# A change to a kernel

A Trainium2 kernel in Tile. Each change is traced through the code before it is run; then its result is given, and at the end why.

## The inputs

The reference program's inputs, by name, type and shape:

~~~text
L0_attn_x: float32 [4, 2048, 256]
L0_attn_weight_qkv: float32 [256, 768]
L0_attn_out_w: float32 [256, 256]
L0_attn_out_b: float32 [256]
L0_ffn_W_r: float32 [256, 256]
L0_ffn_W_k: float32 [256, 256]
L0_ffn_W_v: float32 [256, 256]
L0_ffn_mu_r: float32 [256]
L0_ffn_mu_k: float32 [256]
~~~

## The kernel

This version passes the check below.

~~~python
import concourse.bass as bass
import concourse.tile as tile
from concourse import mybir
from concourse.masks import make_identity
F32 = mybir.dt.float32
F32R = mybir.dt.float32r
F16 = mybir.dt.float16
I32 = mybir.dt.int32
AF = mybir.ActivationFunctionType
ALU = mybir.AluOpType
AX = mybir.AxisListType
B, N, D = 4, 2048, 256
P = 128
NCH = N // 512
QB = 256
NBLK = N // QB
KT = N // P
EPS = 1e-5
PSC = 32768.0
WSC = 2.0 ** 14
HSC = 2.0 ** 10
KSC = 2.0 ** -53
TSC = 2.0 ** -8
HEAD_BLOCKS = 3
HEAD = """
wl/wk/act aL@0 pw/4/c aL@1 aL@2 wl/wq/sync aS@0 aS@1 wlo/wk/1/act gX/wk wl/wv/sync pw/4/e
wlo/wq/0/act pw/8/a aV@1 aS@2 pw/4/f gX/wq aL@3 gM/0 aS@3 gT aL@4 aL@5 aV@3 wlo/wv/2/act aP@1
wl/ow/sync aN@0/act wl/w_k/sync gY aN@1/pool aS@4 aS@5 aM@1/act pw/8/b aM@0/act aP@3 aL@6 aV@5
aD@0/pool aL@7 aN@2/act wl/w_v/sync gB aU@0/01 aN@3/act gP gM/1 aM@3/dve aS@6 aD@1/pool aS@7
aM@2/act gH/0 gL/0 aP@5 aN@4/act aV@7 pw/4/g aD@2/pool pw/4/h aU@0/2 gH/1 gL/1 tM@0/0 aM@4/act
aU@2/01 aD@3/pool aN@5/dve tH@0/0 aM@5/dve tM@0/1 aD@4/dve tH@0/1 vM aD@5/dve aP@7 aN@6/dve aU@2/2
aM@6/dve aN@7/act aM@7/act tL@0/0 tL@0/1 aD@7/dve tM@1/0 aL@10 aU@4 tH@1/0 aD@6/pool aS@10
sM@0/0/0/0 xX/w_v aU@6 tM@1/1 sM@0/0/0/1 tH@1/1 sM@0/0/1/0 wl/w_r/sync sM@0/0/1/1 xX/w_k vW
sM@0/1/0/0/z sM@0/1/0/1/z ld@1 tL@1/0 sX@0/0/0 wc ld@0 sM@0/1/1/0 sM@0/1/1/1 gE tL@1/1 sX@0/0/1
sB@0/0 xX/w_r xX/w_o sE@0/0/0 sX@0/1/0 sH@0/0/0 sL@0/0/0 sM@1/0/1/0 aP@10 xX/mu sE@0/0/1 sH@0/0/1
sM@1/0/1/1 xT sX@0/1/1 sM@1/0/0/0 sM@1/0/0/1 sB@0/1 aL@9 sE@0/1/1 aL@11 aL@8 sL@0/0/1 tM@2 sX@1/0/1
xY sH@0/1/1 sE@0/1/0 sL@0/1/1 sH@0/1/0 sX@1/0/0 sB@1/0 tH@2 pw/8/d tM@3 sL@0/1/0 sM@1/1/0/0 sE@1/0/0
sM@1/1/0/1 sT@0/0/0 sM@1/1/1/0 aS@11 aN@10/act tL@2 sE@1/0/1 aS@8 sH@1/0/1 sH@1/0/0 aS@9 sX@1/1/0
sM@1/1/1/1 tH@3 sX@1/1/1 sT@0/0/1 sT@0/1/0 xB sB@1/1 aM@10/pool pv@0/0/8 sL@1/0/1 sL@1/0/0 sE@1/1/1
xP aP@8 sT@0/1/1 sE@1/1/0 aP@11 sT@1/0/1 ws/w_r sM@2/0/0 sH@1/1/0 sH@1/1/1 sM@2/0/1 aN@8/pool
sX@2/0/0 sL@1/1/0 sX@2/0/1 sT@1/0/0 sB@2/0 dn@0 aM@8/pool sT@1/1/0 pv@0/8/16 ws/w_k ws/w_v sM@2/1/0
sL@1/1/1 aL@13 sM@2/1/1 sE@2/0/0 ws/w_o aP@9 sT@1/1/1 zH@0 zL@0 sE@2/0/1 sH@2/0/1 sH@2/0/0 pj@0
aD@10/dve aD@8/dve sX@2/1/0 aN@9/act sL@2/0/1 sX@2/1/1 aT@8 aM@9/act sL@2/0/0 aT@10 sB@2/1 pv@1/0/8
y@0 bS@0 aN@11/dve aL@12 sE@2/1/0 aD@9/pool aM@11/dve sT@2/0/1 bP@0 sH@2/1/0 bN@0/act/act tL@3
sL@2/1/0 sE@2/1/1 bA@0/dve cS@0 sT@2/1/0 sH@2/1/1 aD@11/pool cP@0 sT@2/0/0 aT@9 sL@2/1/1 ld@2
sT@2/1/1 pv@1/8/16
"""
LOOP = """
sM@0/0/0 yy@-5 sM@0/0/1 aS@9 zH@-2 dS@-5 hF@-3/act/act zL@-2 dP@-5 sX@0/0/1 kM@-4 pj@-2 dn@-2
pv@-1/0/8 sX@0/0/0 sB@0/0 hN@-3/act/act y@-2 tM@1 aP@9 sM@0/1/0 dN@-5/act/act sM@0/1/1 aN@9/pool
hX@-3/pool kR@-4 dA@-5/pool aT@8 bS@-2 hC@-3 kA@-4 sE@0/0/0 sE@0/0/1 bP@-2 sH@0/0/0 sH@0/0/1 hT@-3
sL@0/0/0 bN@-2/act/act rM@-4 hO@-3/dve sL@0/0/1 tH@1 aL@11 pv@-1/8/16 hD@-3/pool ld@0 sT@0/0/1
aM@9/pool uH@-4 sX@0/1/0 sX@0/1/1 rT@-4 bA@-2/pool sB@0/1 sE@0/1/0 mk@-3 kH@-3 sH@0/1/0 cS@-2
uL@-4/pool sE@0/1/1 oM@-4 sH@0/1/1 tL@1 sL@0/1/0 sT@0/0/0 mr@-3 sL@0/1/1 st@-5 kL@-3/pool sT@0/1/0
rH@-3 rL@-3/pool sT@0/1/1 aD@9/pool cP@-2
"""
TAIL_BLOCKS = 5
TAIL = """
yy@T10 zH@T7 tM@T4 tH@T4 tL@T4 sM@T5/0/1 sM@T5/0/0 zL@T7 pj@T7 kM@T9 tM@T3 dn@T7 hF@T8/act/pool
sX@T5/0/1 sX@T5/0/0 hN@T8/pool/pool sB@T5/0 y@T7 dS@T10 dn@T6 hX@T8/pool sE@T5/0/0 sE@T5/0/1
sH@T5/0/1 sM@T5/1/0 sX@T5/1/0 sH@T5/0/0 sL@T5/0/0 hT@T8 tH@T3 sM@T5/1/1 hC@T8 sL@T5/0/1 sX@T5/1/1
pv@T6/0/8 sB@T5/1 sM@T4/0/0 sT@T5/0/0 hO@T8/pool hD@T8/dve tL@T3 bS@T7 rM@T9 sE@T5/1/0 kR@T9
sM@T4/0/1 bP@T7 sE@T5/1/1 mr@T8 sH@T5/1/0 sX@T4/0/0 bN@T7/act/pool kA@T9 uH@T9/dve sT@T5/0/1
pv@T6/8/16 sL@T5/1/0 sM@T4/1/1 sH@T5/1/1 mk@T8 sX@T4/0/1 rT@T9 sB@T4/0 sL@T5/1/1 rH@T8/dve bA@T7/dve
sE@T4/0/1 uL@T9/dve cS@T7 zH@T6 kH@T8/dve sM@T4/1/0 cP@T7 sT@T5/1/1 dP@T10 kL@T8/pool zL@T6
sE@T4/0/0 sX@T4/1/1 sH@T4/0/1 sX@T4/1/0 pj@T6 hC@T7 y@T6 sL@T4/0/1 kM@T8 sB@T4/1 bS@T6
dN@T10/act/pool sT@T5/1/0 kR@T8 sH@T4/0/0 kA@T8 oM@T9 hF@T7/pool/pool hN@T7/act/act bP@T6 sT@T4/0/1
hX@T7/pool yy@T9 pv@T5/0/8 dS@T9 sE@T4/1/1 sM@T3/0/1 hT@T7 hO@T7/pool bN@T6/dve/act sE@T4/1/0
rL@T8/dve bA@T6/dve tM@T2 sH@T4/1/1 sL@T4/0/0 hD@T7/pool tH@T2 cS@T6 sX@T3/0/1 tL@T2 mk@T7 sH@T4/1/0
sL@T4/1/1 kH@T7/act sM@T3/0/0 pv@T5/8/16 cP@T6 hF@T6/act/dve hN@T6/act/act rM@T8 sT@T4/0/0 kL@T7/dve
hX@T6/pool sX@T3/0/0 hC@T6 wR/w_v/dve dn@T5 zH@T5 uH@T8/act sB@T3/0 zL@T5 hT@T6 uL@T8/dve sT@T4/1/1
kM@T7 pj@T5 rT@T8 sE@T3/0/0 dP@T9 sL@T4/1/0 mr@T7 y@T5 hO@T6/dve sE@T3/0/1 bS@T5 dN@T9/dve/pool
rH@T7/dve sM@T3/1/0 kR@T7 hC@T5 dA@T10/dve ld@T5 rL@T7/dve hD@T6/pool oM@T8 sT@T4/1/0 sM@T3/1/1
sX@T3/1/0 bP@T5 pv@T4/0/8 pv@T4/8/16 bN@T5/act/act sH@T3/0/0 wR/w_k/pool sM@T2/0/1 sX@T3/1/1
bA@T5/pool sL@T3/0/0 sH@T3/0/1 cS@T5 sT@T3/0/0 yy@T8 sB@T3/1 mk@T6 kA@T7 cP@T5 sM@T2/0/0 sE@T3/1/1
sL@T3/0/1 rM@T7 uH@T7/act sH@T3/1/1 sE@T3/1/0 zH@T4 uL@T7/dve sL@T3/1/1 sH@T3/1/0 hN@T5/dve/pool
hF@T5/act/act sT@T3/0/1 mr@T6 dS@T8 hX@T5/pool sX@T2/0/1 kH@T6/act zL@T4 sX@T2/0/0 st@T10 rT@T7
dP@T8 kL@T6/pool oM@T7 kM@T6 sM@T2/1/0 sB@T2/0 dA@T9/dve hT@T5 sE@T2/0/1 sL@T3/1/0 yy@T7 sE@T2/0/0
rH@T6/act dn@T4 sH@T2/0/1 hO@T5/dve rL@T6/pool dS@T7 sH@T2/0/0 pj@T4 y@T4 hD@T5/pool sM@T2/1/1 ld@T4
st@T9 sT@T3/1/1 dP@T7 tM@T1 sL@T2/0/1 kR@T6 bS@T4 mr@T5 sT@T3/1/0 pv@T3/0/8 tH@T1 bP@T4 sX@T2/1/1
sX@T2/1/0 kA@T6 sB@T2/1 pv@T3/8/16 sL@T2/0/0 tL@T1 dN@T7/act/pool bN@T4/pool/act sE@T2/1/0
dA@T7/pool sH@T2/1/0 sM@T1/0/0 mk@T5 kH@T5/pool bA@T4/dve cS@T4 dn@T3 sE@T2/1/1 sT@T2/0/0 sM@T1/0/1
kL@T5/pool sT@T2/0/1 rM@T6 cP@T4 kM@T5 zH@T3 hN@T4/act/dve sH@T2/1/1 zL@T3 sL@T2/1/0 hF@T4/act/act
ld@T1 sL@T2/1/1 rT@T6 sX@T1/0/0 sX@T1/0/1 hX@T4/pool rH@T5/pool sB@T1/0 uH@T6/pool sE@T1/0/1
sT@T2/1/0 pj@T3 kR@T5 sH@T1/0/1 uL@T6/pool rL@T5/pool sE@T1/0/0 dN@T8/act/pool y@T3/01/q sM@T1/1/1
bM@T3 hT@T4 hC@T4 wR/w_o/dve oM@T6 kA@T5 sM@T1/1/0 sT@T2/1/1 st@T7 dn@T2 sH@T1/0/0 sX@T1/1/1 yy@T6
rM@T5 hO@T4/pool bQ@T3 hD@T4/dve bR@T3 pv@T2/0/8 ld@T3 sL@T1/0/0 mk@T4 sX@T1/1/0 sB@T1/1
bN@T3/act/pool pv@T2/8/16 sT@T1/0/0 kH@T4/pool dA@T8/dve bA@T3/dve sE@T1/1/0 sL@T1/0/1 sT@T1/0/1
sH@T1/1/0 st@T8 rT@T5 uH@T5/act cS@T3 sE@T1/1/1 dS@T6 cP@T3 mr@T4 dP@T6 hC@T3 kL@T4/pool sL@T1/1/0
hN@T3/act/act hV@T3 sT@T1/1/0 uL@T5/dve rH@T4/act wR/w_r/pool sH@T1/1/1 oM@T5 hW@T3/dve ld@T2 zH@T2
zL@T2 yy@T5/01/q sL@T1/1/1 rL@T4/dve dM@T5 pj@T2 hD@T3/pool kM@T4 mA@T3/r y@T2/01/q bM@T2 pv@T1/0/8
bQ@T2 mB@T3/r/pool mA@T3/k kR@T4 kA@T4 bR@T2 bN@T2/act/pool bA@T2/dve rH@T3/act dQ@T5 cS@T2
sT@T1/1/1 dN@T6/dve/pool mB@T3/k/pool kH@T3/dve uH@T4/pool pv@T1/8/16/0 pv@T1/8/16/1 uL@T4/dve cP@T2
rL@T3/dve zC@T1/0 zC@T1/1 dR@T5 hN@T2/act/act pf@T1/1 dn@T1 dA@T6/dve pf@T1/0 y@T1/0 hV@T2 y@T1/1
hC@T2 bS@T1/0/q dN@T5/act/pool bS@T1/1/q kL@T3/pool hW@T2/act hD@T2/pool rM@T4 rT@T4 st@T6 bY@T1/0
mA@T2/r mk@T2 bP@T1/0/q kH@T2/act bX@T1/0 bP@T1/1/q oM@T4 kM@T3 bY@T1/1 rM@T3 hC@T1 kL@T2/pool
yy@T4/01/q dM@T4 kM@T2 kR@T3 dQ@T4 cS@T1/0/q bX@T1/1 kA@T3 cS@T1/1/q cP@T1/0/q uH@T3/act hQ@T1/0
rT@T3 mB@T2/r/pool cP@T1/1/q hV@T1/0 uL@T3/dve hQ@T1/1 kR@T2 hV@T1/1 dA@T5/dve rH@T2/act hW@T1/act
oM@T3 kA@T2 rL@T2/dve dR@T4 uH@T2/act dN@T4/act/act yy@T3/01/q hD@T1/pool uL@T2/dve mk@T1 dA@T4/dve
rM@T2 st@T5 oM@T2 rT@T2 dM@T3 mr@T1 kf@T1 yy@T2 rf@T1 dQ@T3 dR@T3 st@T4 kR@T1 dS@T2 kA@T1 of@T1/1
rT@T1 of@T1/0 dN@T3/dve/dve dP@T2 dA@T3/dve dN@T2/pool/act st@T3 dA@T2/pool st@T2 yy@T1/1 dS@T1/1/q
dP@T1/1/q yy@T1/0 dY@T1/1 dS@T1/0/q dP@T1/0/q dX@T1/1 st@T1/1 dY@T1/0 dX@T1/0 st@T1/0
"""
def build(tc, x, wqT, wkT, wvT, owT, out_b, w_rT, w_kT, w_vT, mu_r, mu_k, out):
    nc = tc.nc
    NG = B * NBLK
    cp = tc.alloc_tile_pool(name="cp", bufs=1)
    pool = tc.alloc_tile_pool(name="mp", bufs=1)
    ps_s = tc.alloc_tile_pool(name="ps_s", bufs=2, space=bass.MemoryType.PSUM)
    ps_z = tc.alloc_tile_pool(name="ps_z", bufs=1, space=bass.MemoryType.PSUM)
    ps_m = tc.alloc_tile_pool(name="ps_m", bufs=2, space=bass.MemoryType.PSUM)
    bufs_of = {"xa": 8, "x": 6, "y": 2, "h": 2, "y4": 2, "H": 4, "L": 4, "p": 2, "hl": 3, "PT": 2, "X": 9, "XT": 9,
               "tH": 2, "tL": 2, "hT": 2}
    small = {"st": 2, "den": 3, "mx": 3, "bb": 3, "rd": 2, "ds": 2}
    def new(shape, dt, tag, name):
        n = bufs_of.get(tag) or small.get(tag.rstrip("0123456789")) or (6 if shape[-1] < 8 else 1)
        return pool.tile(shape, dt, tag=tag, name=f"{name}_", bufs=n)
    def bank(name, pool=ps_s, tag="s"):
        return pool.tile([P, 2, 512], F32, tag=tag, name=f"{name}_")
    def new_m(name, g=None, shape=(P, 2, QB)):
        if g == NG - 1:
            return bank(name)[:, :, 0:QB]
        return ps_m.tile(list(shape), F32, tag="m", name=f"{name}_")
    ident = cp.tile([P, P], F32, name="ident")
    nhalf = cp.tile([P, P], F32, name="nhalf")
    bias_bc = cp.tile([P, D], F32, name="bias_bc")
    mus = cp.tile([P, 4], F32, name="mus")
    mu_ks, mu_rs = mus[:, 0:2], mus[:, 2:4]
    GH = cp.tile([P, 2, D], F16, name="GH")
    GL = cp.tile([P, 2, D], F16, name="GL")
    esc = cp.tile([P, 1], F32, name="esc")
    nesc = cp.tile([P, 1], F32, name="nesc")
    ones = cp.tile([8, P], F32, name="ones")
    sm = cp.tile([P, 8], F32, name="sm")
    mx5 = cp.tile([P, 5], F32, name="mx5")
    m51 = cp.tile([8, 8], F32, name="m51")
    two = cp.tile([P, 3, 5], F32, name="two")
    sc = cp.tile([P, 8], F32, name="sc")
    WP = {k: (cp.tile([P, 2, D], F16, name=k + "H"), cp.tile([P, 2, D], F16, name=k + "L"))
          for k in ("w_o", "w_r", "w_k", "w_v")}
    ops, T, X, XT = {}, {}, {}, {}
    def op(f):
        ops[f.__name__] = f
        return f
    def copy(e, dst, src):
        if e == "act":
            nc.scalar.copy(dst, src)
        else:
            eng(e).tensor_copy(dst, src)
    def eng(e):
        return {"dve": nc.vector, "pool": nc.gpsimd, "sync": nc.sync, "act": nc.scalar}[e]
    def mm_group(out_ap, pairs):
        for i, (l, r) in enumerate(pairs):
            nc.tensor.matmul(out_ap, l, r, start=(i == 0), stop=(i == len(pairs) - 1))
    def three(a, b):
        return ((a[0], b[0]), (a[0], b[1]), (a[1], b[0]))
    def rows(t, g):
        b, q = divmod(g, NBLK)
        return t[b, q * QB:(q + 1) * QB, :].rearrange("(j p) d -> p j d", p=P)
    def blk(tag, g):
        if (tag, g) not in T:
            T[tag, g] = new([P, 2, QB], F32, "xa" if g == NG - 1 and tag in ("mk", "mr", "ka") else tag, f"{tag}{g}")
        return T[tag, g]
    def cut(js):
        return slice(int(js[0]), int(js[-1]) + 1)
    def first(key, *made):
        if key not in T:
            T[key] = tuple(new(sh, F32, tag, f"{tag}{key[0]}{key[1]}") for tag, sh in made)
        return T[key]
    def stats(k, src, g, js="01", nm=True):
        st, mv, ve = first(("s" + k, g), ("st", [P, 2, 6]), ("mv", [P, 2, 2]), ("ve", [P, 2, 2]))
        for j in map(int, js):
            nc.vector.bn_stats(st[:, j, :], src[:, j, :])
        for j in map(int, js):
            nc.vector.bn_aggr(mv[:, j, :], st[:, j, :])
        if k == "c":
            nc.vector.tensor_scalar(ve[:, 0, cut(js)], mv[:, cut(js), 1], EPS, hs2, ALU.add, ALU.mult)
        else:
            nc.vector.tensor_scalar(ve[:, 0, cut(js)], mv[:, cut(js), 1], epsd if k == "d" else EPS, None, ALU.add)
        if nm:
            nc.vector.tensor_scalar(ve[:, 1, cut(js)], mv[:, cut(js), 0], -1.0, None, ALU.mult)
    def power(k, g, js="01", with_nm=True):
        ve = T["s" + k, g][2]
        rs, nm = first(("rn" + k, g), ("rs", [P, 2]), ("nm", [P, 2]))
        nc.gpsimd.tensor_tensor(rs[:, cut(js)], ve[:, 0, cut(js)], nhalf[:, cut(js)], ALU.pow)
        if with_nm:
            nc.gpsimd.tensor_tensor(nm[:, cut(js)], ve[:, 1, cut(js)], rs[:, cut(js)], ALU.mult)
    def sums(k, g):
        return first(("q" + k, g), ("sq", [P, 2]), ("mq", [P, 2]), ("vq", [P, 2]))
    def mean(k, g):
        nc.gpsimd.tensor_scalar(sums(k, g)[1], sums(k, g)[0], -1.0 / D, None, ALU.mult)
    def squares(k, src, g):
        junk = new([P, D], F16, "junk", f"junk{k}{g}")
        for j in range(2):
            nc.scalar.activation(junk, src[:, j, :], AF.Square, bias=sums(k, g)[1][:, j:j + 1],
                                 accum_out=sums(k, g)[2][:, j:j + 1])
    def power_q(k, g):
        sq, mq, vq = sums(k, g)
        rs, nm = first(("rn" + k, g), ("rs", [P, 2]), ("nm", [P, 2]))
        if k == "d":
            nc.gpsimd.tensor_scalar(vq, vq, 1.0 / D, epsd, ALU.mult, ALU.add)
        else:
            nc.gpsimd.tensor_scalar(vq, vq, 1.0 / D, EPS, ALU.mult, ALU.add)
        nc.gpsimd.tensor_tensor(rs, vq, nhalf[:, 0:2], ALU.pow)
        nc.gpsimd.tensor_tensor(nm, mq, rs, ALU.mult)
    def center(k, t, g, js):
        for j in map(int, js):
            nc.vector.tensor_scalar(t[:, j, :], t[:, j, :], T["s" + k, g][1][:, j, 0:1], None, ALU.subtract)
    def add_scaled(k, t, g, js):
        for j in map(int, js):
            x = T["x", g][:, j, :]
            nc.vector.scalar_tensor_tensor(x, t[:, j, :], T["rn" + k, g][0][:, j:j + 1], x, ALU.mult, ALU.add)
    def stats2(g):
        c, o = divmod(g, 2)
        st, mv, ve = first(("sA", c), ("pst", [P, 4, 6]), ("pmv", [P, 4, 2]), ("pve", [P, 2, 4]))
        for j in range(2):
            nc.vector.bn_stats(st[:, 2 * o + j, :], T["xa", g][:, j, :])
        for j in range(2):
            nc.vector.bn_aggr(mv[:, 2 * o + j, :], st[:, 2 * o + j, :])
    def power2(g):
        ve = T["sA", g // 2][2]
        rs, nm = first(("rnA", g // 2), ("prs", [P, 4]), ("pnm", [P, 4]))
        nc.gpsimd.tensor_tensor(rs, ve[:, 0, :], nhalf[:, 0:4], ALU.pow)
        nc.gpsimd.tensor_tensor(nm, ve[:, 1, :], rs, ALU.mult)
    def norm(e, dst, src, k, g, j):
        if k == "a" and g < NBLK:
            rs, nm = T["rnA", g // 2]
            j += 2 * (g % 2)
        else:
            rs, nm = T["rn" + k, g]
        if e == "act":
            nc.scalar.activation(dst, src, AF.Identity, bias=nm[:, j:j + 1], scale=rs[:, j:j + 1])
        else:
            eng(e).tensor_scalar(dst, src, rs[:, j:j + 1], nm[:, j:j + 1], ALU.mult, ALU.add)
    def split(k, g, e, src, dst):
        eng(e).tensor_tensor(dst[1], src, dst[0], ALU.subtract)
    def pair(k, g):
        T[k, g] = new([P, 2, QB], F16, "H", f"H{k}{g}"), new([P, 2, QB], F16, "L", f"L{k}{g}")
        return T[k, g]
    R = {}
    def half(M, g, tag):
        c = g // 2
        if c not in M:
            if c < NCH:
                R[tag, c] = new([P, 3, 4, P], F16, tag, f"{tag}{c}")
                M[c] = R[tag, c].rearrange("p a j d -> p j a d")
            else:
                M[c] = new([P, 4, 3, P], F16, tag, f"{tag}{c}")
        return M[c][:, 2 * (g % 2):2 * (g % 2) + 2]
    @op
    def aL(g, q="sync"):
        eng(q).dma_start(out=blk("xa", g), in_=rows(x, g))
    @op
    def aS(g):
        if g < NBLK:
            stats2(g)
        else:
            stats("a", T["xa", g], g)
    @op
    def aP(g):
        if g < NBLK:
            power2(g)
        else:
            power("a", g)
    @op
    def aN(g, e):
        Xh = half(X, g, "X")
        for j in range(2):
            norm(e, Xh[:, j, 0:2, :], T["xa", g][:, j, :].rearrange("p (a d) -> p a d", a=2), "a", g, j)
    @op
    def aM(g, e):
        assert g // 2 in X
        for j in range(2):
            xh = T["xa", g][:, j, P:D]
            norm(e, xh, xh, "a", g, j)
    @op
    def aD(g, e):
        Xh = half(X, g, "X")
        eng(e).tensor_tensor(Xh[:, :, 2, :], T["xa", g][:, :, P:D], Xh[:, :, 1, :], ALU.subtract)
    @op
    def aT(g):
        nc.sync.dma_start_transpose(out=half(XT, g, "XT").rearrange("p j a t -> p (j a) t"),
                                    in_=half(X, g, "X").rearrange("p j a d -> p (j a d)"))
    @op
    def aV(g):
        st, mv, ve = T["sA", g // 2]
        nc.vector.tensor_scalar(ve[:, 0, :], mv[:, :, 1], EPS, None, ALU.add)
        nc.vector.tensor_scalar(ve[:, 1, :], mv[:, :, 0], -1.0, None, ALU.mult)
    @op
    def aU(g, a="012"):
        half(XT, g, "XT"), half(X, g, "X")
        nc.sync.dma_start_transpose(out=R["XT", g // 2][:, cut(a)].rearrange("p a j t -> p (a j) t"),
                                    in_=R["X", g // 2][:, cut(a)].rearrange("p a j d -> p (a j d)"))
    @op
    def tM(g, ms="01"):
        js = slice(2 * (g % 2), 2 * (g % 2) + 2)
        xl, xhH, xhL = (XT[g // 2][:, js, a, :] for a in range(3))
        if ("tps", g) not in T:
            T["tps", g] = new_m(f"tps{g}")
        ps = T["tps", g]
        for m in map(int, ms):
            ms = slice(m * P, (m + 1) * P)
            mm_group(ps[:, m, :], [(GH[:, 0, ms], xl), (GL[:, 0, ms], xl), (GH[:, 1, ms], xhH),
                                   (GL[:, 1, ms], xhH), (GH[:, 1, ms], xhL)])
    @op
    def tH(g, ms="01"):
        if ("tH", g) not in T:
            T["tH", g] = new([P, 2, QB], F16, "tH", f"tH{g}")
        nc.scalar.activation(T["tH", g][:, cut(ms)], T["tps", g][:, cut(ms)], AF.Copy, scale=TSC)
    @op
    def tL(g, ms="01"):
        if ("tL", g) not in T:
            T["tL", g] = new([P, 2, QB], F16, "tL", f"tL{g}")
        m = cut(ms)
        nc.vector.scalar_tensor_tensor(T["tL", g][:, m], T["tps", g][:, m], TSC, T["tH", g][:, m], ALU.mult,
                                       ALU.subtract)
    @op
    def sM(g, i, h, ks="01", ps="s"):
        i, h = int(i), int(h)
        first(("den", g), ("den", [P, 2, 2]))
        first(("mx", g, i), ("mx", [P, 2]))
        if ("PT", g) not in T:
            T["PT", g] = new([P, 2, KT, QB], F16, "PT", f"PT{g}")
        if ("s", g, i, h) not in T:
            T["s", g, i, h] = (ps_s if ps == "s" else ps_z).tile([P, 2, 512], F32, tag=ps, name=f"s{g}_{i}_{h}")
        s = T["s", g, i, h]
        th, tl = T["tH", g], T["tL", g]
        qs = slice(i * P, (i + 1) * P)
        for k in map(int, ks):
            xl, xhH, xhL = (XT[(g // NBLK) * NCH + 2 * h + k][:, :, a, :] for a in range(3))
            mm_group(s[:, k, :], [(th[:, 0, qs], xl), (tl[:, 0, qs], xl), (th[:, 1, qs], xhH),
                                  (tl[:, 1, qs], xhH), (th[:, 1, qs], xhL)])
    @op
    def sX(g, i, h):
        i, h = int(i), int(h)
        nc.vector.tensor_reduce(T["mx", g, i][0][:, h:h + 1], T["s", g, i, h], AX.XY, ALU.max)
    @op
    def sB(g, i):
        i = int(i)
        mx, = T.pop(("mx", g, i))
        T["bb", g, i] = bb = new([P, 1], F32, "bb", f"bb{g}_{i}")
        nc.vector.tensor_scalar(bb, mx[:, 0:1], mx[:, 1:2], nesc, ALU.max, ALU.mult)
    @op
    def sE(g, i, h):
        i, h = int(i), int(h)
        T["p", g, i, h] = p = new([P, 1024], F32, "p", f"p{g}_{i}_{h}")
        nc.scalar.activation(p, T.pop(("s", g, i, h)).rearrange("p a q -> p (a q)"), AF.Exp, bias=T["bb", g, i],
                             scale=esc, accum_out=T["den", g][0][:, i, h:h + 1])
    @op
    def sH(g, i, h):
        i, h = int(i), int(h)
        T["hl", g, i, h] = hl = new([P, 2, 1024], F16, "hl", f"hl{g}_{i}_{h}")
        nc.scalar.activation(hl[:, 0, :], T["p", g, i, h], AF.Copy, scale=PSC)
    @op
    def sL(g, i, h):
        i, h = int(i), int(h)
        hl = T["hl", g, i, h]
        nc.vector.scalar_tensor_tensor(hl[:, 1, :], T.pop(("p", g, i, h)), PSC, hl[:, 0, :], ALU.mult, ALU.subtract)
    @op
    def sT(g, i, h):
        i, h = int(i), int(h)
        nc.sync.dma_start_transpose(out=T["PT", g][:, h, :, i * P:(i + 1) * P],
                                    in_=T.pop(("hl", g, i, h)).rearrange("p a k -> p (a k)"))
    @op
    def pv(g, k0, k1, cs="01"):
        if ("z", g) not in T:
            T["z", g] = bank(f"z{g}", ps_z, "z")
            T["z", g, 0], T["z", g, 1] = T["z", g][:, 0, 0:QB], T["z", g][:, 1, 0:QB]
            if g == NG - 1:
                T["z", g, 1] = bank(f"z1{g}")[:, 0, 0:QB]
        PT = T["PT", g]
        for kt in range(int(k0), int(k1)):
            xl, xhH, xhL = (X[(g // NBLK) * NCH + kt // 4][:, kt % 4, a, :] for a in range(3))
            pH, pL = PT[:, kt // 8, kt % 8, :], PT[:, kt // 8, 8 + kt % 8, :]
            for c in cs:
                prs = ((xhH, pH), (xhH, pL), (xhL, pH)) if c == "1" else ((xl, pH), (xl, pL))
                for n, (a, p) in enumerate(prs):
                    nc.tensor.matmul(T["z", g, int(c)], a, p, start=(kt == 0 and n == 0),
                                     stop=(kt == KT - 1 and n == len(prs) - 1))
    def tok_mm(name, A, W, g, js="01"):
        if (name, g) not in T:
            T[name, g] = new_m(f"{name}{g}", g)
        ps = T[name, g]
        for j in map(int, js):
            ts = slice(j * P, (j + 1) * P)
            mm_group(ps[:, j, :], [(a[:, c, ts], w[:, c, :]) for c in range(2) for a, w in three(A, W)])
    @op
    def ld(g):
        nc.sync.dma_start(out=blk("x", g), in_=rows(x, g))
    @op
    def zH(g, cs="01"):
        if ("zp", g) not in T:
            pair("zp", g)
        nc.scalar.activation(T["zp", g][0][:, cut(cs), :], T["z", g][:, cut(cs), 0:QB], AF.Copy, scale=1.0 / PSC)
    @op
    def zL(g, cs="01"):
        H, L = T["zp", g]
        nc.vector.scalar_tensor_tensor(L[:, cut(cs), :], T["z", g][:, cut(cs), 0:QB], 1.0 / PSC, H[:, cut(cs), :],
                                       ALU.mult, ALU.subtract)
    @op
    def pj(g, js="01"):
        tok_mm("op", T["zp", g], WP["w_o"], g, js)
    @op
    def dn(g):
        d, = T.pop(("den", g))
        ds, T["rd", g] = new([P, 2], F32, "ds", f"ds{g}"), new([P, 2], F32, "rd", f"rd{g}")
        nc.vector.tensor_tensor(ds, d[:, :, 0], d[:, :, 1], ALU.add)
        nc.vector.tensor_scalar(ds, ds, sig["w_o"], None, ALU.mult)
        nc.vector.reciprocal(T["rd", g], ds)
    @op
    def y(g, js="01", q=""):
        t, rd = blk("y", g), T["rd", g]
        for j in map(int, js):
            ps = T["op", g, j] if g == NG - 1 else T["op", g][:, j, :]
            nc.vector.scalar_tensor_tensor(t[:, j, :], ps, rd[:, j:j + 1], bias_bc, ALU.mult, ALU.add,
                                           **({"accum_out": sums("b", g)[0][:, j:j + 1]} if q else {}))
    @op
    def bM(g):
        mean("b", g)
    @op
    def bQ(g):
        squares("b", T["y", g], g)
    @op
    def bR(g):
        power_q("b", g)
    @op
    def bS(g, js="01", q=""):
        stats("b", T["y", g], g, js, not q)
    @op
    def bP(g, js="01", q=""):
        power("b", g, js, not q)
    @op
    def bY(g, js="01"):
        center("b", T["y", g], g, js)
    @op
    def bX(g, js="01"):
        add_scaled("b", T["y", g], g, js)
    def norms(k, dst, src, g, es, js):
        for j in map(int, js):
            norm(es[j], dst[:, j, :], src[:, j, :], k, g, j)
    @op
    def bN(g, e0, e1, js="01"):
        norms("b", T["y", g], T["y", g], g, (e0, e1), js)
    @op
    def bA(g, e, js="01"):
        xs = T["x", g][:, cut(js), :]
        eng(e).tensor_tensor(xs, xs, T["y", g][:, cut(js), :], ALU.add)
    @op
    def cS(g, js="01", q=""):
        stats("c", T["x", g], g, js, not q)
    @op
    def cP(g, js="01", q=""):
        power("c", g, js, not q)
    @op
    def hQ(g, js="01"):
        for j in map(int, js):
            nc.vector.tensor_scalar(blk("h", g)[:, j, :], T["x", g][:, j, :], T["sc", g][1][:, j, 0:1],
                                    T["rnc", g][0][:, j:j + 1], ALU.subtract, ALU.mult)
    @op
    def hN(g, e0, e1, js="01"):
        norms("c", blk("h", g), T["x", g], g, (e0, e1), js)
    @op
    def hF(g, e0, e1, js="01"):
        if ("hh", g) not in T:
            T["hh", g] = new([P, 2, 2, D], F16, "hh", f"hh{g}")
        norms("c", T["hh", g][:, :, 0, :], T["x", g], g, (e0, e1), js)
    @op
    def hX(g, e):
        hh = T["hh", g]
        eng(e).tensor_tensor(hh[:, :, 1, :], T["h", g], hh[:, :, 0, :], ALU.subtract)
    @op
    def hT(g):
        T["ht", g] = new([P, 2, 2, 2, P], F16, "ht", f"ht{g}")
        nc.sync.dma_start_transpose(out=T["ht", g].rearrange("p j a c t -> p (j a c) t"),
                                    in_=T.pop(("hh", g)).rearrange("p j a d -> p (j a d)"))
    @op
    def hO(g, e):
        t = T.pop(("ht", g))
        out_ = T["hT", g][:, :, 1:QB + 1].rearrange("p c (j t) -> p j c t", j=2)
        eng(e).tensor_tensor(out_, t[:, :, 0], t[:, :, 1], ALU.add)
    @op
    def hV(g, js="01"):
        if ("ht", g) not in T:
            T["ht", g] = new_m(f"ht{g}", g)
        for c in range(2):
            for j in map(int, js):
                nc.tensor.transpose(T["ht", g][:, c, j * P:(j + 1) * P], T["h", g][:, j, c * P:(c + 1) * P], ident)
    @op
    def hC(g):
        T["hT", g] = t = new([P, 2, QB + 1], F32, "hT", f"hT{g}")
        if g % NBLK == 0:
            nc.gpsimd.memset(t[:, :, 0:1], 0.0)
        else:
            nc.gpsimd.tensor_copy(t[:, :, 0:1], T["hT", g - 1][:, :, QB:QB + 1])
    @op
    def hW(g, e="act"):
        copy(e, T["hT", g][:, :, 1:QB + 1], T["ht", g])
    @op
    def hD(g, e):
        t = T["hT", g]
        eng(e).tensor_tensor(blk("dd", g), t[:, :, 1:QB + 1], t[:, :, 0:QB], ALU.subtract)
    def mix(k, mu, g):
        t, m = T["hT", g], blk(k, g)
        for c in range(2):
            nc.vector.scalar_tensor_tensor(m[:, c, :], T["dd", g][:, c, :], mu[:, c:c + 1], t[:, c, 0:QB],
                                           ALU.mult, ALU.add)
    @op
    def mk(g):
        mix("mk", mu_ks, g)
    @op
    def mr(g):
        mix("mr", mu_rs, g)
    @op
    def mA(g, k):
        m, mu = blk("m" + k, g), {"k": mu_ks, "r": mu_rs}[k]
        for c in range(2):
            nc.scalar.activation(m[:, c, :], T["dd", g][:, c, :], AF.Copy, scale=mu[:, c:c + 1])
    @op
    def mB(g, k, e):
        m = blk("m" + k, g)
        eng(e).tensor_tensor(m, m, T["hT", g][:, :, 0:QB], ALU.add)
    @op
    def kH(g, e="act"):
        copy(e, pair("kp", g)[0], T["mk", g])
    @op
    def rH(g, e="act"):
        copy(e, pair("rp", g)[0], T["mr", g])
    @op
    def kL(g, e):
        split("k", g, e, T["mk", g], T["kp", g])
    @op
    def rL(g, e):
        split("r", g, e, T["mr", g], T["rp", g])
    @op
    def kM(g):
        T["k", g] = ps = new_m(f"k{g}", g)
        for m in range(2):
            ms = slice(m * P, (m + 1) * P)
            mm_group(ps[:, m, :], [(w[:, c, ms], a[:, c, :]) for c in range(2)
                                   for w, a in three(WP["w_k"], T["kp", g])])
    @op
    def kR(g):
        nc.scalar.activation(blk("ka", g), T["k", g], AF.Relu, scale=KSC)
    @op
    def kA(g):
        ka = T["ka", g]
        nc.vector.scalar_tensor_tensor(ka, T["k", g], 0.0, ka, ALU.max, ALU.mult)
    @op
    def uH(g, e="act"):
        copy(e, pair("up", g)[0], T["ka", g])
    @op
    def uL(g, e="dve"):
        split("u", g, e, T["ka", g], T["up", g])
    @op
    def rM(g):
        tok_mm("r", T["rp", g], WP["w_r"], g)
    @op
    def rT(g):
        nc.scalar.activation(blk("th", g), T["r", g], AF.Tanh, scale=rsc)
    @op
    def oM(g, js="01"):
        tok_mm("o", T["up", g], WP["w_v"], g, js)
    @op
    def yy(g, js="01", q=""):
        if q:
            for j in map(int, js):
                nc.vector.scalar_tensor_tensor(blk("y4", g)[:, j, :], T["th", g][:, j, :], 1.0, T["o", g][:, j, :],
                                               ALU.add, ALU.mult, accum_out=sums("d", g)[0][:, j:j + 1])
            return
        j = cut(js)
        ps = T["o", g, int(js)] if g == NG - 1 else T["o", g][:, j, :]
        nc.vector.scalar_tensor_tensor(blk("y4", g)[:, int(js), :] if g == NG - 1 else blk("y4", g)[:, j, :],
                                       T["th", g][:, int(js), :] if g == NG - 1 else T["th", g][:, j, :], 1.0, ps,
                                       ALU.add, ALU.mult)
    @op
    def dS(g, js="01", q=""):
        stats("d", T["y4", g], g, js, not q)
    @op
    def dM(g):
        mean("d", g)
    @op
    def dQ(g):
        squares("d", T["y4", g], g)
    @op
    def dR(g):
        power_q("d", g)
    @op
    def dP(g, js="01", q=""):
        power("d", g, js, not q)
    @op
    def dY(g, js="01"):
        center("d", T["y4", g], g, js)
    @op
    def dX(g, js="01"):
        add_scaled("d", T["y4", g], g, js)
    @op
    def dN(g, e0, e1, js="01"):
        norms("d", T["y4", g], T["y4", g], g, (e0, e1), js)
    @op
    def dA(g, e, js="01"):
        xs = T["x", g][:, cut(js), :]
        eng(e).tensor_tensor(xs, xs, T["y4", g][:, cut(js), :], ALU.add)
    @op
    def st(g, js="01"):
        nc.sync.dma_start(out=rows(out, g)[:, cut(js), :], in_=T["x", g][:, cut(js), :])
    W32 = {}
    @op
    def wR(_, k, e):
        W32[k] = new([P, 2, D], F32, "xa", "W32" + k)
        eng(e).tensor_tensor(W32[k], WP[k][0], WP[k][1], ALU.add)
    @op
    def zC(g, cs="01"):
        if ("zf", g) not in T:
            T["zf", g] = new([P, 2, QB], F32, "xa", f"zf{g}")
        for c in map(int, cs):
            nc.scalar.activation(T["zf", g][:, c, :], T["z", g, c], AF.Copy, scale=1.0 / PSC)
    def tok32(name, a, k, g, js):
        for j in map(int, js):
            T[name, g, j] = (bank(f"{name}{j}{g}", ps_z, "z") if (name, j) == ("o", 0) else bank(f"{name}{j}{g}"))[:, 0, 0:QB]
            ts = slice(j * P, (j + 1) * P)
            mm_group(T[name, g, j], [(a[:, c, ts], W32[k][:, c, :]) for c in range(2)])
    @op
    def pf(g, js="01"):
        tok32("op", T["zf", g], "w_o", g, js)
    @op
    def rf(g):
        T["r", g] = ps = new_m(f"r{g}", g)
        for j in range(2):
            mm_group(ps[:, j, :], [(T["mr", g][:, c, j * P:(j + 1) * P], W32["w_r"][:, c, :]) for c in range(2)])
    @op
    def of(g, js="01"):
        tok32("o", T["ka", g], "w_v", g, js)
    @op
    def kf(g):
        T["k", g] = ps = new_m(f"k{g}", g)
        for m in range(2):
            mm_group(ps[:, m, :], [(W32["w_k"][:, c, m * P:(m + 1) * P], T["mk", g][:, c, :]) for c in range(2)])
    srcs = {"wq": wqT, "wk": wkT, "wv": wvT, "ow": owT, "w_k": w_kT, "w_r": w_rT, "w_v": w_vT}
    tags = {"wq": "mk", "wk": "mr", "wv": "h", "ow": "y", "w_k": "ka", "w_r": "th", "w_v": "y4", "w16": "x", "w_o": "dd"}
    W = {}
    gm, gb, p2, rp = (sm[:, i:i + 1] for i in range(4))
    FIVE = ("w_o", "w_r", "w_k", "w_v", "mu")
    sig = {k: two[:, 2, i:i + 1] for i, k in enumerate(FIVE)}
    hs2, rsc, phi, epsd = (sc[:, i:i + 1] for i in range(4))
    def scratch(k):
        W[k] = new([P, 2, D], F32, tags[k], "scr_" + k)
        return W[k]
    def outer(ps, a, b, cs="01"):
        for c in map(int, cs):
            mm_group(ps[:, c, :], [(a[:, e, c * P:(c + 1) * P], b[:, e, :]) for e in range(2)])
    @op
    def wl(_, k, q):
        eng(q).dma_start(out=scratch(k), in_=srcs[k].rearrange("(c p) d -> p c d", p=P))
    @op
    def wc(_):
        nc.sync.dma_start(out=bias_bc, in_=out_b.partition_broadcast(P))
        nc.sync.dma_start(out=mu_ks, in_=mu_k.rearrange("(c p) -> p c", p=P))
        nc.sync.dma_start(out=mu_rs, in_=mu_r.rearrange("(c p) -> p c", p=P))
    @op
    def wlo(_, k, n, e):
        w16 = W["w16"].rearrange("p c d -> p (c d)").bitcast(F16).rearrange("p (a c d) -> p a c d", a=4, c=2)[:, int(n)]
        copy(e, w16, W[k][:, :, 0:P])
        copy(e, W[k][:, :, 0:P], w16)
    @op
    def pw(_, n, k=""):
        ps = new_m("warm", None, (P, P))
        for _ in range(int(n)):
            nc.tensor.matmul(ps, nhalf, nhalf, start=True, stop=True)
    @op
    def gM(_, c):
        if "g" not in W:
            W["g"] = new_m("gps")
        outer(W["g"], W["wq"], W["wk"], c)
    @op
    def gX(_, k):
        nc.vector.tensor_reduce(sm[:, 5 + (k == "wk"):6 + (k == "wk")], W[k], AX.XY, ALU.max, apply_absolute_value=True)
    @op
    def gT(_):
        W["mt"] = new_m("mt", None, (1, 2, P))
        for i in range(2):
            nc.tensor.transpose(W["mt"][:, i, :], sm[:, 5 + i:6 + i], ident)
    @op
    def gY(_):
        nc.vector.tensor_reduce(sm[0:1, 0:2], W["mt"], AX.X, ALU.max)
        nc.vector.tensor_scalar(sm[0:1, 4:5], sm[0:1, 0:1], sm[0:1, 1:2], 2.0 ** -100, ALU.mult, ALU.max)
    @op
    def gB(_):
        W["gb"] = new_m("gbp", None, (P, 1))
        nc.tensor.matmul(W["gb"], ones[0:1, :], sm[0:1, 4:5], start=True, stop=True)
    @op
    def gP(_):
        nc.vector.tensor_scalar(p2.bitcast(I32), W["gb"].bitcast(I32), 0x7F800000, None, ALU.bitwise_and)
        nc.vector.reciprocal(rp, p2)
        nc.vector.tensor_scalar(rp, rp, 64.0, None, ALU.mult)
    @op
    def gH(_, c):
        c = int(c)
        nc.scalar.activation(GH[:, c, :], W["g"][:, c, :], AF.Copy, scale=rp)
    @op
    def gL(_, c):
        c = int(c)
        nc.vector.scalar_tensor_tensor(GL[:, c, :], W["g"][:, c, :], rp, GH[:, c, :], ALU.mult, ALU.subtract)
    @op
    def gE(_):
        nc.vector.tensor_scalar(esc, p2, 0.25, None, ALU.mult)
        nc.vector.tensor_scalar(nesc, p2, -0.25, None, ALU.mult)
    @op
    def vM(_):
        W["v"] = new_m("vps")
        outer(W["v"], W["wv"], W["ow"])
    @op
    def vW(_):
        nc.scalar.copy(scratch("w_o"), W["v"])
    @op
    def xX(_, k):
        src = mus if k == "mu" else W[k]
        i = FIVE.index(k)
        nc.vector.tensor_reduce(mx5[:, i:i + 1], src, AX.X if k == "mu" else AX.XY, ALU.max, apply_absolute_value=True)
    @op
    def xT(_):
        W["m5"] = new_m("m5", None, (5, P))
        nc.tensor.transpose(W["m5"], mx5, ident)
    @op
    def xY(_):
        nc.vector.tensor_reduce(m51[0:5, 5:6], W["m5"], AX.X, ALU.max)
        nc.vector.tensor_scalar(m51[0:5, 0:5], ident[0:5, 0:5], m51[0:5, 5:6], None, ALU.mult)
    @op
    def xB(_):
        W["b5"] = new_m("b5", None, (P, 5))
        nc.tensor.matmul(W["b5"], ones[0:5, :], m51[0:5, 0:5], start=True, stop=True)
    @op
    def xP(_):
        v, p, r = two[:, 0, :], two[:, 1, :], two[:, 2, :]
        ts = nc.vector.tensor_scalar
        ts(v[:, 0:4], W["b5"][:, 0:4], 2.0 ** -100, None, ALU.max)
        ts(v[:, 4:5], W["b5"][:, 4:5], 2.0, 1.0, ALU.mult, ALU.add)
        ts(p.bitcast(I32), v.bitcast(I32), 0x7F800000, None, ALU.bitwise_and)
        nc.vector.reciprocal(r, p)
        ts(r[:, 0:4], r[:, 0:4], WSC, None, ALU.mult)
        ts(r[:, 4:5], r[:, 4:5], HSC, None, ALU.mult)
        ts(hs2, p[:, 4:5], p[:, 4:5], HSC ** -2, ALU.mult, ALU.mult)
        ts(rsc, p[:, 4:5], p[:, 1:2], 0.5 / HSC / WSC, ALU.mult, ALU.mult)
        ts(phi, r[:, 2:3], r[:, 4:5], (2 * KSC) ** 0.5, ALU.mult, ALU.mult)
        ts(phi, phi, phi, r[:, 3:4], ALU.mult, ALU.mult)
        ts(phi, phi, 2.0 ** 60, None, ALU.min)
        ts(epsd, phi, phi, EPS, ALU.mult, ALU.mult)
        ts(epsd, epsd, 1e-37, None, ALU.max)
    @op
    def ws(_, k):
        nc.scalar.activation(WP[k][0], W[k], AF.Copy, scale=sig[k])
        nc.vector.scalar_tensor_tensor(WP[k][1], W[k], sig[k], WP[k][0], ALU.mult, ALU.subtract)
    def run(words, it=0):
        for w in words.split():
            name, *args = w.split("/")
            name, _, g = name.partition("@")
            g = NG - int(g[1:]) if g.startswith("T") else it + int(g or 0)
            if 0 <= g < NG:
                ops[name](g, *args)
    with tc.manual_schedule():
        nc.gpsimd.memset(nhalf, -0.5)
        nc.scalar.activation(ones, nhalf[0:8, :], AF.Copy, scale=-2.0)
        make_identity(nc, ident)
        scratch("w16")
        run(HEAD)
        for it in range(HEAD_BLOCKS, NG - TAIL_BLOCKS):
            run(LOOP, it)
        run(TAIL)
    for pl in (ps_m, ps_z, ps_s, pool, cp):
        pl.release()
def kernel(**inputs):
    import numpy as np
    import concourse.bacc as _bacc
    from concourse.bass_utils import run_bass_kernel_spmd as _run
    a = {k[3:]: np.asarray(v) for k, v in inputs.items()}
    S = D // 4
    def roll(v, ax):
        return np.roll(v, S, axis=ax)
    def cc(v):
        return np.ascontiguousarray(v)
    wT = roll(a["attn_weight_qkv"].T, 1)
    arrays = {
        "x": cc(roll(a["attn_x"], 2)),
        "wqT": cc(wT[0:D]), "wkT": cc(wT[D:2 * D]), "wvT": cc(wT[2 * D:3 * D]),
        "owT": cc(roll(a["attn_out_w"].T, 1)),
        "out_b": cc(roll(a["attn_out_b"], 0)),
        "w_rT": cc(roll(roll(a["ffn_W_r"].T, 0), 1)),
        "w_kT": cc(roll(roll(a["ffn_W_k"].T, 0), 1)),
        "w_vT": cc(roll(roll(a["ffn_W_v"].T, 0), 1)),
        "mu_r": cc(roll(a["ffn_mu_r"], 0)),
        "mu_k": cc(roll(a["ffn_mu_k"], 0)),
    }
    nc = _bacc.Bacc("TRN2", target_bir_lowering=False, num_devices=1)
    ins = {}
    feed = {}
    for k, v in arrays.items():
        ins[k] = nc.dram_tensor(f"in_{k}_dram", v.shape, mybir.dt.from_np(v.dtype), kind="ExternalInput").ap()
        feed[f"in_{k}_dram"] = v
    out = nc.dram_tensor("out_0_dram", (B, N, D), F32, kind="ExternalOutput").ap()
    with tile.TileContext(nc) as tc:
        build(tc, out=out, **ins)
    r = _run(nc, [feed], core_ids=[0])
    return np.ascontiguousarray(np.roll(r.results[0]["out_0_dram"], -S, axis=2))
~~~

## The check

Each version is built for the chip and then run in the instruction-level simulator with its race detector on. The run must end, and the outputs must be finite and agree with the reference within bounds. A version can fail by a data race, a semaphore race, a deadlock, NaN or inf, wrong values, a read of memory that it has not written, or a refusal by the build. The simulator fills memory that was never written with NaN and refuses most reads of bytes that still belong to an earlier tile. Tile gives a tile its slot at its first write; tiles of one tag take their slots in the order in which the code first writes them, while other ready work may be reordered; a deadlock over slots is found when the kernel is built.

## Change 1, to the kernel above

~~~diff
--- before.py
+++ after.py
@@ -126,8 +126,8 @@
     bias_bc = cp.tile([P, D], F32, name="bias_bc")
     mus = cp.tile([P, 4], F32, name="mus")
     mu_ks, mu_rs = mus[:, 0:2], mus[:, 2:4]
-    GH = cp.tile([P, 2, D], F16, name="GH")
-    GL = cp.tile([P, 2, D], F16, name="GL")
+    GH = [cp.tile([P, D], F16, name=f"GH{c}") for c in range(2)]
+    GL = [cp.tile([P, D], F16, name=f"GL{c}") for c in range(2)]
     esc = cp.tile([P, 1], F32, name="esc")
     nesc = cp.tile([P, 1], F32, name="nesc")
     ones = cp.tile([8, P], F32, name="ones")
@@ -295,24 +295,31 @@
     def tM(g, ms="01"):
         js = slice(2 * (g % 2), 2 * (g % 2) + 2)
         xl, xhH, xhL = (XT[g // 2][:, js, a, :] for a in range(3))
-        if ("tps", g) not in T:
-            T["tps", g] = new_m(f"tps{g}")
-        ps = T["tps", g]
         for m in map(int, ms):
+            if g == 0:
+                T["tps", g, m] = (bank(f"tz{g}", ps_z, "z") if m else new_m(f"tps{g}"))[:, 0, 0:QB]
+            elif ("tps", g) not in T:
+                T["tps", g] = ps = new_m(f"tps{g}")
+                T["tps", g, 0], T["tps", g, 1] = ps[:, 0, :], ps[:, 1, :]
             ms = slice(m * P, (m + 1) * P)
-            mm_group(ps[:, m, :], [(GH[:, 0, ms], xl), (GL[:, 0, ms], xl), (GH[:, 1, ms], xhH),
-                                   (GL[:, 1, ms], xhH), (GH[:, 1, ms], xhL)])
+            mm_group(T["tps", g, m], [(GH[0][:, ms], xl), (GL[0][:, ms], xl), (GH[1][:, ms], xhH),
+                                   (GL[1][:, ms], xhH), (GH[1][:, ms], xhL)])
+    def part(k, g, ms):
+        return T[k, g] if ms == "01" else T[k, g, int(ms)]
     @op
     def tH(g, ms="01"):
-        if ("tH", g) not in T:
-            T["tH", g] = new([P, 2, QB], F16, "tH", f"tH{g}")
-        nc.scalar.activation(T["tH", g][:, cut(ms)], T["tps", g][:, cut(ms)], AF.Copy, scale=TSC)
+        if g == 0:
+            T["tH", g, int(ms)] = new([P, QB], F16, "tH_" + ms, f"tH{g}{ms}")
+        elif ("tH", g) not in T:
+            T["tH", g] = t = new([P, 2, QB], F16, "tH", f"tH{g}")
+            T["tH", g, 0], T["tH", g, 1] = t[:, 0], t[:, 1]
+        nc.scalar.activation(part("tH", g, ms), part("tps", g, ms), AF.Copy, scale=TSC)
     @op
     def tL(g, ms="01"):
         if ("tL", g) not in T:
             T["tL", g] = new([P, 2, QB], F16, "tL", f"tL{g}")
-        m = cut(ms)
-        nc.vector.scalar_tensor_tensor(T["tL", g][:, m], T["tps", g][:, m], TSC, T["tH", g][:, m], ALU.mult,
+            T["tL", g, 0], T["tL", g, 1] = T["tL", g][:, 0], T["tL", g][:, 1]
+        nc.vector.scalar_tensor_tensor(part("tL", g, ms), part("tps", g, ms), TSC, part("tH", g, ms), ALU.mult,
                                        ALU.subtract)
     @op
     def sM(g, i, h, ks="01", ps="s"):
@@ -324,12 +331,12 @@
         if ("s", g, i, h) not in T:
             T["s", g, i, h] = (ps_s if ps == "s" else ps_z).tile([P, 2, 512], F32, tag=ps, name=f"s{g}_{i}_{h}")
         s = T["s", g, i, h]
-        th, tl = T["tH", g], T["tL", g]
+        th, tl = (T["tH", g, 0], T["tH", g, 1]), T["tL", g]
         qs = slice(i * P, (i + 1) * P)
         for k in map(int, ks):
             xl, xhH, xhL = (XT[(g // NBLK) * NCH + 2 * h + k][:, :, a, :] for a in range(3))
-            mm_group(s[:, k, :], [(th[:, 0, qs], xl), (tl[:, 0, qs], xl), (th[:, 1, qs], xhH),
-                                  (tl[:, 1, qs], xhH), (th[:, 1, qs], xhL)])
+            mm_group(s[:, k, :], [(th[0][:, qs], xl), (tl[:, 0, qs], xl), (th[1][:, qs], xhH),
+                                  (tl[:, 1, qs], xhH), (th[1][:, qs], xhL)])
     @op
     def sX(g, i, h):
         i, h = int(i), int(h)
@@ -668,9 +675,9 @@
             nc.tensor.matmul(ps, nhalf, nhalf, start=True, stop=True)
     @op
     def gM(_, c):
-        if "g" not in W:
-            W["g"] = new_m("gps")
-        outer(W["g"], W["wq"], W["wk"], c)
+        for e in map(int, c):
+            W["g", e] = bank(f"gps{e}")[:, 0, 0:QB]
+            mm_group(W["g", e], [(W["wq"][:, i, e * P:(e + 1) * P], W["wk"][:, i, :]) for i in range(2)])
     @op
     def gX(_, k):
         nc.vector.tensor_reduce(sm[:, 5 + (k == "wk"):6 + (k == "wk")], W[k], AX.XY, ALU.max, apply_absolute_value=True)
@@ -695,11 +702,11 @@
     @op
     def gH(_, c):
         c = int(c)
-        nc.scalar.activation(GH[:, c, :], W["g"][:, c, :], AF.Copy, scale=rp)
+        nc.scalar.activation(GH[c], W["g", c], AF.Copy, scale=rp)
     @op
     def gL(_, c):
         c = int(c)
-        nc.vector.scalar_tensor_tensor(GL[:, c, :], W["g"][:, c, :], rp, GH[:, c, :], ALU.mult, ALU.subtract)
+        nc.vector.scalar_tensor_tensor(GL[c], W["g", c], rp, GH[c], ALU.mult, ALU.subtract)
     @op
     def gE(_):
         nc.vector.tensor_scalar(esc, p2, 0.25, None, ALU.mult)
~~~

### Trace

1. The diff, hunk by hunk.
 - Constants: `GH` and `GL` go from one `[P, 2, D]` F16 tile each to lists of two `[P, D]` F16 tiles in `cp`.
 - `tM`: block 0 writes two separate PSUM tiles, half 0 from `ps_m` tag "m" and half 1 from `ps_z` tag "z". Other blocks keep one "m" tile and register its halves as `T["tps", g, 0]` and `T["tps", g, 1]`.
 - `tH`, `tL`, `part`: block 0 has two `[P, QB]` F16 tiles under the new tags "tH_0" and "tH_1". Other blocks register halves of the old tile. `tL` stays one tile with registered halves.
 - `sM`: `th` becomes a pair of halves.
 - `gM`: the "m" tile "gps" becomes two "s" tiles in `ps_s`, keyed `W["g", e]`.
 - `gH`, `gL`: these read `W["g", c]` and write `GH[c]` and `GL[c]`.

2. `GH` and `GL`. Could the two tiles of a comprehension share one slot of `cp`, where `bufs=1`? They carry distinct names, "GH0" and "GH1". `WP` in the passing code makes eight tiles in a comprehension, separated only by `name=k + "H"` and `name=k + "L"`, all live together to the tail (`wR` adds both tiles of a pair there). With one shared slot that kernel could not run, so the name separates tiles. Bytes are unchanged: 2 × 512 for each of GH and GL. `GH[0][:, ms]` is `[128, 128]` F16, a legal stationary operand, as the old slice was.

3. Who writes them before `tM@0/0`? HEAD runs `gP gM/1 ... gH/0 gL/0 ... gH/1 gL/1 tM@0/0`. All four tiles are complete before the first group reads them. `GH[c]` is passed without a slice; `nhalf` and `bias_bc` are passed that way already.

4. `gM` arithmetic. The old `outer` for c gave pairs `(a[:, e, c*P:(c+1)*P], b[:, e, :])` over e. The new pairs are `(W["wq"][:, i, e*P:(e+1)*P], W["wk"][:, i, :])` over i, so e takes the place of c and the product is the same. The output `bank(...)[:, 0, 0:QB]` is `[128, 256]` F32, 1024 bytes in one bank. `gM/0` makes `W["g", 0]` and `gM/1` makes `W["g", 1]`; `gH` and `gL` index `int(c)`, the same integers.

5. Slots of "s": two slots of 4 KiB, two banks each. First writes in code order are gps0, gps1, s0_0_0, s0_0_1, then later score tiles. Can s0_0_0 wait for ever on gps0? The last reader of gps0 is `gL/0` and of gps1 is `gL/1`, both ahead of `tM@0/0`, which is ahead of `sM@0/0/0/0`. `gL` needs `rp` from `gP`, which needs `gB`, a TensorE matmul placed before `gM/1`. No PE instruction before these stands on an "s" slot held by them. No cycle.

6. Slots of "m": two slots of one bank. Previously gps held one from `gM/0` to `gL/1`; now it is absent, so `mt`, the warm tiles and `gbp` have more room. From `tM@0/0`: tps0 takes one, `vM` another, and `tM@1/0` needs a third. tps0 is freed by `tL@0/0`, which HEAD puts before `tM@1/0`. Trip order: `tM@0/0`, `tH@0/0`, `tM@0/1`, `tH@0/1`, `vM`, `tL@0/0`, `tL@0/1`, `tM@1/0`. This closes.

7. Slot of "z": one slot of two banks. First writes: tz0 (`tM@0/1`), s0_1_0 (`sM@0/1/0/0/z`), z0 (`pv@0/0/8`). Does another tile hold the slot at `tM@0/1`? No earlier HEAD word uses `ps_z`. tz0's last reader is `tL@0/1`, ahead of `sM@0/1/0/0/z`. s0_1_0 is read by `sX@0/1/0` and `sE@0/1/0`, both before `pv@0/0/8`. The order holds. PSUM total stays 4 + 2 + 2 = 8 banks.

8. Accumulation bits. The Trainium skill's PSUM page says a group's first matmul clears bits over the whole bank, on the quadrants it writes, and overwrites. Each `mm_group` starts with `start=(i == 0)`, and gps0, gps1, tps0 and tz0 each hold one group in their bank. s0_1_0 later reuses tz0's bank with its own start, and writes all 512 columns of both banks before `sX` reads them. The unwritten columns of gps and tz are never read, because every reader uses the `0:QB` slice of index 0.

9. `tM` loop by hand. For g=0, ms="0": `T["tps", 0, 0]` is `[:, 0, 0:QB]` of a `[P, 2, 256]` tile. For ms="1": m=1 selects the z bank. For g=1, ms="0": no key `("tps", 1)`, so it and both halves are stored; ms="1" finds them. For g=2, ms="01": the first trip makes the tile and the second reuses it. `ms` is rebound to a slice inside the loop; is the iteration disturbed? `map(int, ms)` was formed from the string before the rebinding, so no. The last block, g=31 (`tM@T1`), takes `new_m(f"tps{g}")` without a g, so it stays a plain "m" tile.

10. `tH` and `tL` by hand. Is `tH` for g=0 ever called with "01"? HEAD has only `tH@0/0` and `tH@0/1`, LOOP starts at it=3 with `tH@1` (g=4), and TAIL goes to g=31. For g=0, `part` returns `T["tH", 0, 0]` and `T["tps", 0, 0]`, each `[128, 256]`. For g=1 the keys `T["tH", 1, 0]` are set before `part` looks. For "01" `part` returns whole `[P, 2, QB]` tiles, matching shapes on all three operands of `tL`. `tL` registers its halves at creation, so `tL@0/1` and `tL@1/1` find theirs.

11. `sM` reads `T["tH", g, 0]` and `T["tH", g, 1]`: set for g=0 by two calls and for all others at tile creation. `th[0][:, qs]` is `[128, 128]`. No remaining line reads `T["tH", 0]` whole.

12. Tags. "tH_0" is in neither dictionary, since stripping digits gives "tH_", and its last dimension of 256 gives one buffer. It is written once, so no slot wait arises. In "tH" the two slots now go first to g=1 and g=2; tH3 waits on tH1, whose last reader `sM@1/1/1/1` stands just before `tH@3`. Nothing circular there.

13. Space. Growth is 1024 bytes. Large tags come to about 177 KiB, `cp` to about 13 KiB and the small tiles to a few KiB, near 193 KiB against about 208 KiB usable. This clears with more than 10 KiB left.

14. Bank conflicts. ACT reading tps0 during `tM@0/1` and PE writing tz0 touch different banks, as do gps0 and gps1. `tL` of a half reads the same tile as `tH` of that half but depends on that `tH`'s output, so those two reads are ordered.

15. Weighing: no fault found. The riskiest new access is tz0 in the single "z" slot, which s0_1_0 and z0 also need; it closes because `tL@0/1` precedes `sM@0/1/0/0/z` in HEAD and depends only on earlier work. The forecast is that the version passes.

Verdict before the run: it passes the check (chance of passing: 94 in 100).

### Result

The version passed the check. It also gave the right result on a Trainium2 chip.

## Why change 1 passed

A near version deadlocked:

~~~text
DeadlockException: Deadlock detected!
Tile tH10__353 (needed by I-354, InstActivation from kernel.py::317) is waiting for a slot of tag 'tH0' of pool 'mp' (bufs=1); all of that tag's slots are held by tH00__306.
Tile tps11__377 (needed by I-378, InstMatmult from kernel.py::154) is waiting for a slot of tag 'm' of pool 'ps_m' (bufs=2); all of that tag's slots are held by tps10__343, vps__319.
If the tiles on a line above must be live at the same time, raise bufs= for their tag or give some of them another tag.
  line 807, in kernel: with tile.TileContext(nc) as tc:
~~~

From that version to this one:

~~~diff
--- before.py
+++ after.py
@@ -111,5 +111,5 @@
     ps_m = tc.alloc_tile_pool(name="ps_m", bufs=2, space=bass.MemoryType.PSUM)
     bufs_of = {"xa": 8, "x": 6, "y": 2, "h": 2, "y4": 2, "H": 4, "L": 4, "p": 2, "hl": 3, "PT": 2, "X": 9, "XT": 9,
-               "tH": 2, "tH0": 1, "tH1": 1, "tL": 2, "hT": 2}
+               "tH": 2, "tL": 2, "hT": 2}
     small = {"st": 2, "den": 3, "mx": 3, "bb": 3, "rd": 2, "ds": 2}
     def new(shape, dt, tag, name):
@@ -296,30 +296,29 @@
         js = slice(2 * (g % 2), 2 * (g % 2) + 2)
         xl, xhH, xhL = (XT[g // 2][:, js, a, :] for a in range(3))
-        if ms == "01":
-            T["tps", g] = ps = new_m(f"tps{g}")
-            T["tps", g, 0], T["tps", g, 1] = ps[:, 0, :], ps[:, 1, :]
         for m in map(int, ms):
-            if ("tps", g, m) not in T:
-                T["tps", g, m] = (bank(f"tz{g}", ps_z, "z") if (g, m) == (0, 1) else new_m(f"tps{g}{m}"))[:, 0, 0:QB]
+            if g == 0:
+                T["tps", g, m] = (bank(f"tz{g}", ps_z, "z") if m else new_m(f"tps{g}"))[:, 0, 0:QB]
+            elif ("tps", g) not in T:
+                T["tps", g] = ps = new_m(f"tps{g}")
+                T["tps", g, 0], T["tps", g, 1] = ps[:, 0, :], ps[:, 1, :]
             ms = slice(m * P, (m + 1) * P)
             mm_group(T["tps", g, m], [(GH[0][:, ms], xl), (GL[0][:, ms], xl), (GH[1][:, ms], xhH),
                                    (GL[1][:, ms], xhH), (GH[1][:, ms], xhL)])
-    def TH(g, ms):
-        return T["tH", g] if ms == "01" else T["tH", g, int(ms)]
+    def part(k, g, ms):
+        return T[k, g] if ms == "01" else T[k, g, int(ms)]
     @op
     def tH(g, ms="01"):
-        if ms == "01":
+        if g == 0:
+            T["tH", g, int(ms)] = new([P, QB], F16, "tH_" + ms, f"tH{g}{ms}")
+        elif ("tH", g) not in T:
             T["tH", g] = t = new([P, 2, QB], F16, "tH", f"tH{g}")
             T["tH", g, 0], T["tH", g, 1] = t[:, 0], t[:, 1]
-        else:
-            T["tH", g, int(ms)] = new([P, QB], F16, "tH" + (ms if g < 2 else ""), f"tH{g}{ms}")
-        ps = T["tps", g] if ms == "01" else T["tps", g, int(ms)]
-        nc.scalar.activation(TH(g, ms), ps, AF.Copy, scale=TSC)
+        nc.scalar.activation(part("tH", g, ms), part("tps", g, ms), AF.Copy, scale=TSC)
     @op
     def tL(g, ms="01"):
         if ("tL", g) not in T:
             T["tL", g] = new([P, 2, QB], F16, "tL", f"tL{g}")
-        ps = T["tps", g] if ms == "01" else T["tps", g, int(ms)]
-        nc.vector.scalar_tensor_tensor(T["tL", g] if ms == "01" else T["tL", g][:, int(ms)], ps, TSC, TH(g, ms), ALU.mult,
+            T["tL", g, 0], T["tL", g, 1] = T["tL", g][:, 0], T["tL", g][:, 1]
+        nc.vector.scalar_tensor_tensor(part("tL", g, ms), part("tps", g, ms), TSC, part("tH", g, ms), ALU.mult,
                                        ALU.subtract)
     @op
~~~

The change could most easily have deadlocked at block 1 in HEAD: `tM@1/0 ... tH@1/0 sM@0/0/0/0 ... tM@1/1 ... sM@0/0/0/1`. Block 0's scores must finish before its `tH` half is free, and most of them stand behind `tM@1/1`.

Here, in `tM` and `tH`, only `if g == 0:` makes split tiles. Block 1 takes one "m" tile (`T["tps", g] = ps = new_m(f"tps{g}")`), so `tM@1/1` claims no new slot, and its `tH` uses tag "tH" with two slots, apart from "tH_0".

The near version split block 1 too. `"tH" + (ms if g < 2 else "")` put tH10 on 'tH0' with `"tH0": 1`, held by tH00; `new_m(f"tps{g}{m}")` made tps11 a third "m" tile beside tps10 and vps. The message names both waits. The rest of the ring is read from the code: tps10 is freed by `tL@1/0`, which needs tH10; vps by `vW`, behind `tH@1/0` on ScalarE; tH00 by score matmuls behind `tM@1/1` on TensorE.

The deciding rule, from the message, is that a tile waits while its tag's slots are all held. The chip run also gave the right result; the near version left no program to run.

The trace in hindsight. Steps 9, 10 and 12 decide the case: block 1 stores both PSUM halves from one tile, its `tH` halves come from one tile, and tag "tH_0" is written once, so no wait on block 0's half can arise. Step 6 stops its "m" count at `tM@1/0`; step 9's `ms="1" finds them` supplies the rest, since `tM@1/1` allocates nothing.

Recounted: the new tags add 2 × 512 = 1024 bytes; PSUM is 4 + 2 + 2 = 8 banks; `sM@1/1/1/1` does stand directly before `tH@3`. The pass settles, for this build, the reuse of the "z" slot and the naming of the comprehension tiles in step 2.

To carry over. When a tile is split into per-half tiles under a fixed word order, check for each later block whether its second half claims a new slot ahead of the matmuls that free the earlier block's tiles, in PSUM and SBUF tags together.
